# A change to a kernel

A Trainium2 kernel in Tile. Each change is traced through the code before it is run; then its result is given, and at the end why.

## The inputs

The reference program's inputs, by name, type and shape:

~~~text
x: float32 [6250, 64]
src: int32 [206250]
dst: int32 [206250]
edge_attr_64: float32 [206250, 64]
L0_gnn_W3: float32 [128, 64]
L0_gnn_b3: float32 [128]
L0_gnn_W4: float32 [64, 128]
L0_gnn_b4: float32 [64]
L2_gnn_mlp_w1: float32 [64, 64]
L2_gnn_mlp_b1: float32 [64]
L2_gnn_mlp_w2: float32 [64, 64]
L2_gnn_mlp_b2: float32 [64]
L2_gnn_Bw: float32 [64, 64]
L2_gnn_Bb: float32 [64]
L2_gnn_Cw: float32 [64, 64]
L2_gnn_Cb: float32 [64]
L2_gnn_pAw: float32 [64, 64]
L2_gnn_pAb: float32 [64]
L2_gnn_pBw: float32 [64, 64]
L2_gnn_pBb: float32 [64]
~~~

## The kernel

This version passes the check below. Parts that the changes do not touch are left out, as marked.

~~~python
from contextlib import ExitStack
import concourse.bass as bass
import concourse.tile as tile
from concourse import mybir
from concourse.masks import make_identity, make_lower_triangular
from concourse._compat import with_exitstack
F32 = mybir.dt.float32
BF16 = mybir.dt.bfloat16
FP16 = mybir.dt.float16
I32 = mybir.dt.int32
AF = mybir.ActivationFunctionType
OP = mybir.AluOpType
AX = mybir.AxisListType
P = 128
N = 6250
D = 64
NB = 49
NP = NB * P
CB = 7
NC = NB // CB
W = CB * P
E = 206250
J = 8
G = -(-E // (P * J))
EP = G * P * J
# ... lines 26 to 54 left out
):
    nc = tc.nc
    PSUM = bass.MemoryType.PSUM
    const = ctx.enter_context(tc.tile_pool(name="const", bufs=1))
    dram = ctx.enter_context(tc.tile_pool(name="dram", bufs=1, space=bass.MemoryType.DRAM))
    NA = NP * NP // L
    A = dram.tile([NA + P, L], F32, name="A")
    A_chunks = A[:NA, :].rearrange("(c p f) l -> c p (f l)", c=NC, p=P)
    lines = dram.tile([EP], I32, name="lines")
    sums = [dram.tile([NP + P, D], F32, name=f"sums{k}") for k in range(NT)]
    Vp_dram = dram.tile([NP, D], F32, name="Vp_dram")
    ident = const.tile([P, P], F32, name="ident")
# ... lines 67 to 76 left out
    eps = const.tile([P, 1], F32, name="eps")
# ... lines 78 to 80 left out
    X = const.tile([P, NB, D], F32, name="X")
    nc.scalar.dma_start(X, x.rearrange("(b p) f -> p b f", p=P))
    src_i = const.tile([P, G, J], I32, name="src_i")
    nc.sync.dma_start(src_i, src.rearrange("(g p j) -> p g j", p=P, j=J))
    dst_i = const.tile([P, G, J], I32, name="dst_i")
    nc.sync.dma_start(dst_i, dst.rearrange("(g p j) -> p g j", p=P, j=J))
    def column(v, copies, name):
        n = v.shape[0]
        t = const.tile([n * copies, 1], F32, name=name)
        for k in range(copies):
            nc.scalar.dma_start(t[k * n:(k + 1) * n, :], v.unsqueeze(1))
        return t
    def rows(v, name):
        t = const.tile([P, v.shape[0]], F32, name=name)
        nc.scalar.dma_start(t, v.partition_broadcast(P))
        return t
# ... lines 97 to 102 left out
    W3_sb = const.tile([P, D], F32, name="W3_sb")
    nc.scalar.dma_start(W3_sb, W3)
    W4_sb = const.tile([D, P], F32, name="W4_sb")
    nc.scalar.dma_start(W4_sb, W4)
    b3_c = column(b3, 1, "b3_c")
    b4_r = rows(b4, "b4_r")
# ... lines 109 to 127 left out
    W3T = const.tile([D, P], F32, name="W3T")
    W4T = const.tile([P, D], F32, name="W4T")
    deg_dst = const.tile([P, NB], F32, name="deg_dst")
# ... lines 131 to 139 left out
        ipool = ph.enter_context(tc.tile_pool(name="ipool", bufs=1))
# ... lines 141 to 174 left out
        nc.vector.scalar_tensor_tensor(line, s_lo, float(NB), s_hi, op0=OP.mult, op1=OP.add)
        nc.vector.scalar_tensor_tensor(line, chunk, float(NP - 1), line, op0=OP.mult, op1=OP.add)
        nc.vector.scalar_tensor_tensor(line, line, float(CB), d_hi, op0=OP.mult, op1=OP.add)
# ... lines 178 to 182 left out
        digits = {}
# ... lines 184 to 199 left out
            first = bw.tile([P, J, P], BF16, name="first")
            nc.vector.tensor_mul(first, eq, over_tiles)
            before = bw.tile([P, J], I32, name="before")
# ... lines 203 to 218 left out
                lo = bw.tile([P, J, P], BF16, name="lo")
                is_digit(lo, side + "_lo", g)
                hi = bw.tile([P, J, NB], BF16, name="hi")
# ... lines 222 to 227 left out
    node = ctx.enter_context(tc.tile_pool(name="node", bufs=1))
    stat = ctx.enter_context(tc.tile_pool(name="stat", bufs=2))
    def over_features(v, n=NB):
        return v.unsqueeze(2).to_broadcast([P, n, D])
    def over_blocks(v, n):
        return v.unsqueeze(1).to_broadcast([P, n, D])
    def inverse_root(deg, loops, name):
        t = node.tile([P, NB], F32, name=name)
        nc.vector.tensor_scalar(t, deg, float(loops), 1.0, op0=OP.add, op1=OP.max)
        nc.scalar.activation(t, t, AF.Sqrt)
        nc.vector.reciprocal(t, t)
        if not loops:
            some = stat.tile([P, NB], F32, name="some")
            nc.vector.tensor_scalar_min(some, deg, 1.0)
            nc.vector.tensor_mul(t, t, some)
        return t
    norm0 = inverse_root(deg_dst, 1, "norm0")
    norm1 = inverse_root(deg_src, 0, "norm1")
    norm3 = inverse_root(deg_dst, 0, "norm3")
    def normed(scale=None):
        m = stat.tile([P, NB], F32, name="m")
        nc.vector.tensor_reduce(m, X, axis=AX.X, op=OP.add)
        nc.vector.tensor_scalar_mul(m, m, 1.0 / D)
        H = node.tile([P, NB, D], F32, name="H")
        nc.vector.tensor_sub(H, X, over_features(m))
        q = node.tile([P, NB, D], F32, name="q")
        nc.vector.tensor_mul(q, H, H)
        v = stat.tile([P, NB], F32, name="v")
        nc.vector.tensor_reduce(v, q, axis=AX.X, op=OP.add)
        nc.scalar.activation(v, v, AF.Sqrt, bias=eps, scale=1.0 / D)
        nc.vector.reciprocal(v, v)
        nc.vector.scalar_tensor_tensor(H, H, 0.0, over_features(v), op0=OP.max, op1=OP.mult)
        if scale is None:
            return H, None
        U = node.tile([P, NB, D], F32, name="U", bufs=2)
        nc.vector.tensor_mul(U, H, over_features(scale))
        return H, U
    def blocks(c):
        return slice(c * CB, (c + 1) * CB)
    def to_features(pool, psum, t, c):
        p = psum.tile([D, W], F32, name="p_feat")
        for k in range(CB):
            nc.tensor.transpose(p[:, k * P:(k + 1) * P], t[:, c * CB + k, :], ident)
        o = pool.tile([D, W], F32, name="feat")
        nc.scalar.activation(o[:, :512], p[:, :512], AF.Copy)
        nc.vector.tensor_copy(o[:, 512:], p[:, 512:])
        return o
    def to_nodes(psum, t):
        p = psum.tile([P, CB, D], F32, name="p_node")
        for k in range(CB):
            nc.tensor.transpose(p[:, k, :], t[:, k * P:(k + 1) * P], ident[:D, :D])
        return p
# ... lines 280 to 287 left out
            p = psum.tile([D, 2, 512], F32, name="p_sum")
# ... lines 289 to 302 left out
            p = psum.tile([D, W], F32, name="p_sum")
# ... lines 304 to 306 left out
                    p_t = psum.tile([P, W], F32, name="p_t", bufs=2)
# ... lines 308 to 321 left out
    with ExitStack() as ph:
        apool = ph.enter_context(tc.tile_pool(name="apool", bufs=3))
        wpool = ph.enter_context(tc.tile_pool(name="wpool", bufs=2))
        H, U = normed(norm0)
        U2 = node.tile([P, NB, D], F32, name="U", bufs=2)
        with tc.tile_pool(name="ps0", bufs=1, space=PSUM) as psum:
            def hidden(c, y):
                z = wpool.tile([P, CB, D], F32, name="z")
                nc.vector.tensor_add(z, y, U[:, blocks(c), :])
                nc.vector.tensor_mul(z, z, over_features(norm0[:, blocks(c)], CB))
                zT = to_features(wpool, psum, z, 0)
                h = wpool.tile([P, W], F32, name="h")
                p_h = psum.tile([P, W], F32, name="p_h")
                for lo, hi in PIECES:
                    nc.tensor.matmul(p_h[:, lo:hi], W3T, zT[:, lo:hi], start=True, stop=True)
                    nc.scalar.activation(h[:, lo:hi], p_h[:, lo:hi], AF.Relu, bias=b3_c)
                p_v = psum.tile([P, CB, D], F32, name="p_node")
                for k in range(CB):
                    nc.tensor.matmul(p_v[:, k, :], h[:, k * P:(k + 1) * P], W4T,
                                     start=True, stop=True)
                nc.vector.tensor_mul(U2[:, blocks(c), :], p_v,
                                     over_features(norm0[:, blocks(c)], CB))
# ... lines 344 to 352 left out
        with tc.tile_pool(name="ps1", bufs=1, space=PSUM) as psum:
# ... lines 354 to 358 left out
        H, _ = normed()
        with tc.tile_pool(name="ps2", bufs=2, space=PSUM) as psum:
            for c in range(NC):
                hT = to_features(wpool, psum, H, c)
                aT = wpool.tile([D, W], F32, name="aT")
                for lo, hi in PIECES:
                    p_a = psum.tile([D, 512], F32, name="p_a")
# ... lines 366 to 368 left out
                p_v = psum.tile([P, CB, D], F32, name="p_v")
# ... lines 370 to 376 left out
    with ExitStack() as ph:
        mpool = ph.enter_context(tc.tile_pool(name="mpool", bufs=3))
        ps_a = ph.enter_context(tc.tile_pool(name="ps_a", bufs=1, space=PSUM))
        ps_b = ph.enter_context(tc.tile_pool(name="ps_b", bufs=2, space=PSUM))
        def fetch(g):
            v = mpool.tile([P, J, D], F32, name="v")
            for j in range(J):
                nc.gpsimd.indirect_dma_start(
                    out=v[:, j, :], out_offset=None, in_=Vp_dram[:, :],
                    in_offset=bass.IndirectOffsetOnAxis(ap=src_i[:, g, j:j + 1], axis=0))
            return v
        def messages(g, v):
# ... lines 389 to 426 left out
            first = mpool.tile([P, J, P], BF16, name="first")
            nc.vector.tensor_mul(first, eq, over_tiles)
            before = mpool.tile([P, J], I32, name="before")
# ... lines 430 to 438 left out
            for j in range(J):
                nc.gpsimd.indirect_dma_start(
                    out=sums[j % NT][:, :],
                    out_offset=bass.IndirectOffsetOnAxis(ap=idx[:, j:j + 1], axis=0),
# ... lines 443 to 448 left out
        total = node.tile([P, NB, D], F32, name="q")
# ... lines 450 to 464 left out
    with ExitStack() as ph:
        apool = ph.enter_context(tc.tile_pool(name="apool", bufs=3))
        wpool = ph.enter_context(tc.tile_pool(name="wpool", bufs=2))
        psum = ph.enter_context(tc.tile_pool(name="ps3", bufs=2, space=PSUM))
        H, U = normed(norm3)
        for layer in range(3):
            V = node.tile([P, NB, D], F32, name="U", bufs=2) if layer < 2 else None
            def propagated(c, y):
                z = wpool.tile([P, CB, D], F32, name="z")
                s3 = over_features(norm3[:, blocks(c)], CB)
                nc.vector.tensor_mul(z, y, s3)
                if V is not None:
                    nc.vector.tensor_mul(V[:, blocks(c), :], z, s3)
                h = H[:, blocks(c), :]
                nc.vector.tensor_add(h, h, z)
                if V is None:
                    o = X[:, blocks(c), :]
                    nc.vector.scalar_tensor_tensor(o, h, 0.25, o, op0=OP.mult, op1=OP.add)
                    lo, hi = c * W, min((c + 1) * W, N)
                    full = (hi - lo) // P
                    nc.sync.dma_start(
                        out[lo:lo + full * P, :].rearrange("(b p) f -> p b f", p=P),
                        o[:, :full, :])
                    if lo + full * P < hi:
                        nc.sync.dma_start(out[lo + full * P:hi, :], o[:hi - lo - full * P, full, :])
            gather(apool, wpool, psum, U, propagated)
            U = V
ET = mybir.EngineType
COUNT = mybir.dt.float8e4
K1 = EP // P
LOOK = 101
NS = K1 // LOOK * P
# ... lines 497 to 506 stand in the diff
def window(g):
    per = N / E
    lo = max(int(g * P * J * per) - DRIFT, 0) // QN
    hi = min(int((g + 1) * P * J * per) + DRIFT, NP - 1) // QN
    assert hi - lo < P // QN
    return lo
def halves(g):
    b, q = divmod(window(g), P // QN)
    return [(b, q, P // QN)] + [(b + 1, 0, q)] * (q > 0 and b + 1 < NB)
@with_exitstack
def fast(ctx, tc, bad, x, src, dst, edge_attr, W3, b3, W4, b4, w1, b1, w2, b2, Bw, Bb, Cw, Cb,
         pAw, pAb, pBw, pBb, out):
    nc = tc.nc
    PSUM = bass.MemoryType.PSUM
    const = ctx.enter_context(tc.tile_pool(name="const", bufs=1))
# ... lines 522 to 528 stand in the diff
    Vp_dram = dram.tile([NP, D], F32, name="Vp_dram")
    ident = const.tile([P, P], F32, name="ident")
    make_identity(nc, ident)
    ident_b = const.tile([P, P], BF16, name="ident_b")
    nc.vector.tensor_copy(ident_b, ident)
    twice = const.tile([P, D], F32, name="twice")
    nc.vector.tensor_add(twice, ident[:, :D], ident[:, D:])
    eps = const.tile([P, 1], F32, name="eps")
    nc.vector.memset(eps, EPS)
    def column(v, copies, name):
        n = v.shape[0]
        t = const.tile([n * copies, 1], F32, name=name)
        for k in range(copies):
            nc.scalar.dma_start(t[k * n:(k + 1) * n, :], v.unsqueeze(1))
        return t
    def rows(v, name):
        t = const.tile([P, v.shape[0]], F32, name=name)
        nc.scalar.dma_start(t, v.partition_broadcast(P))
        return t
    def diagonal(m, name, pool=const):
# ... lines 549 to 553 left out
    node = ctx.enter_context(tc.tile_pool(name="node", bufs=1, reuse_waits="tile"))
    stat = ctx.enter_context(tc.tile_pool(name="stat", bufs=2, reuse_waits="tile"))
    deg_dst = const.tile([P, NB], F32, name="deg_dst")
    missed = const.tile([P, 3], F32, name="missed")
    def blocks(c):
        return slice(c * CB, (c + 1) * CB)
    def over_features(v, n=CB):
        return v.unsqueeze(2).to_broadcast([P, n, D])
    def over_blocks(v, n):
        return v.unsqueeze(1).to_broadcast([P, n, D])
    def inverse_root(deg, loops, name):
        t = node.tile([P, NB], F32, name=name)
        nc.vector.tensor_scalar(t, deg, float(loops), 1.0, op0=OP.add, op1=OP.max)
        nc.scalar.activation(t, t, AF.Sqrt)
        nc.vector.reciprocal(t, t)
        if not loops:
            some = stat.tile([P, NB], F32, name="some")
            nc.vector.tensor_scalar_min(some, deg, 1.0)
            nc.vector.tensor_mul(t, t, some)
        return t
    def normed(h, X_c):
        m = stat.tile([P, CB], F32, name="m")
        nc.vector.tensor_reduce(m, X_c, axis=AX.X, op=OP.add)
        nc.vector.tensor_scalar_mul(m, m, 1.0 / D)
        nc.vector.tensor_sub(h, X_c, over_features(m))
        q = stat.tile([P, CB, D], F32, name="q")
        nc.vector.tensor_mul(q, h, h)
        v = stat.tile([P, CB], F32, name="v")
        nc.vector.tensor_reduce(v, q, axis=AX.X, op=OP.add)
        nc.scalar.activation(v, v, AF.Sqrt, bias=eps, scale=1.0 / D)
        nc.vector.reciprocal(v, v)
        nc.vector.scalar_tensor_tensor(h, h, 0.0, over_features(v), op0=OP.max, op1=OP.mult)
    def of_nodes(pool):
        return pool.tile([P, NB, 3, D], BF16, name="U3")
    def split(u, U3, c):
        u3 = U3[:, blocks(c), :, :]
        nc.scalar.activation(u3[:, :, 0, :], u, AF.Copy)
        r = stat.tile([P, CB, D], F32, name="r")
        nc.vector.tensor_sub(r, u, u3[:, :, 0, :])
        nc.scalar.activation(u3[:, :, 1, :], r, AF.Copy)
        nc.vector.tensor_sub(u3[:, :, 2, :], r, u3[:, :, 1, :])
    def add_whole(z, U3, c):
        u3 = U3[:, blocks(c), :, :]
        r = stat.tile([P, CB, D], F32, name="r")
        nc.vector.tensor_add(r, u3[:, :, 0, :], u3[:, :, 1, :])
        nc.vector.tensor_add(r, r, u3[:, :, 2, :])
        nc.vector.tensor_add(z, z, r)
    def to_features(pool, psum, t):
        o = pool.tile([D, W], F32, name="feat")
        for lo, hi in ((0, 4), (4, CB)):
            p = psum.tile([P, 512], F32, name="p_node")
            for k in range(lo, hi):
                nc.tensor.transpose(p[:D, (k - lo) * P:(k - lo + 1) * P], t[:, k, :], ident)
            nc.scalar.activation(o[:, lo * P:hi * P], p[:D, :(hi - lo) * P], AF.Copy)
        return o
    def to_nodes(psum, y, n):
        p = psum.tile([P, 512], F32, name="p_node").rearrange("p (b f) -> p b f", f=D)
        for k in range(n):
            nc.tensor.matmul(p[:, k, :], y[:, k * P:(k + 1) * P], twice, start=True, stop=True)
        return p[:, :n, :]
    def spread(p, U3, b, at_block, w, first=0, n=NB):
        for k in range(3):
            i = 3 * (b - first) + k
            half = i % 2
# ... lines 618 to 640 stand in the diff
            pair = dpool.tile([P, K1, 2], F32, name="pair")
            nc.vector.scalar_tensor_tensor(pair[:, :, 0], dst_i, float(NB), hi,
# ... lines 643 to 651 stand in the diff
        count = ipool.tile([P, 128, GQ], BF16, name="count")
        nc.gpsimd.iota(count, pattern=[[1, 128], [0, GQ]], base=0, channel_multiplier=0,
                       allow_small_or_imprecise_dtypes=True)
        turns = ipool.tile([P, 2 * NB, GQ], BF16, name="turns")
        nc.gpsimd.iota(turns, pattern=[[1, NB], [NB, 2], [0, GQ]], base=0, channel_multiplier=0,
                       allow_small_or_imprecise_dtypes=True)
        begin = ipool.tile([P, GC], F32, name="begin")
# ... lines 659 to 751 stand in the diff
                    for k in range(3):
                        less = rpool.tile([P, 9 * P], BF16, name="less", bufs=2)
# ... lines 754 to 851 stand in the diff
        nc.vector.tensor_mul(u, h, over_features(scale[:, blocks(c)]))
        split(u, U3, c)
    def gather(apool, wpool, psum, U3, then, beside=iter(())):
        zeros = wpool.tile([P, 6 * D], BF16, name="zeros", bufs=1)
        nc.vector.memset(zeros, 0.0)
        for c in range(NC):
            p = [psum.tile([P, 512], F32, name=f"p_acc{q}") for q in range(4)]
            for k in range(NC):
                t = apool.tile([P, CB, W], COUNT, name="piece")
                nc.sync.dma_start(t, A[c][:, blocks(k), :])
                for d in range(CB):
                    if k == 0 and d % 2 == 0:
                        nc.tensor.matmul(p[d // 2][:, :6 * D], ident_b, zeros,
                                         start=True, stop=False)
                    for b in range(CB):
                        nc.tensor.matmul(
                            p[d // 2][:, d % 2 * 3 * D:(d % 2 + 1) * 3 * D],
                            t[:, b, d * P:(d + 1) * P],
                            U3[:, k * CB + b, :, :].rearrange("p t f -> p (t f)"),
                            start=False, stop=(k == NC - 1 and b == CB - 1 and d in (1, 3, 5, 6)))
                for _ in range(2 - (c > 0 or k > 4)):
                    next(beside, None)
            z = wpool.tile([P, CB, D], F32, name="zg")
            for q in range(4):
                n = min(2, CB - 2 * q)
                nc.vector.tensor_reduce(
                    z[:, 2 * q:2 * q + n, :],
                    p[q][:, :n * 3 * D].rearrange("p (d t f) -> p d f t", t=3, f=D),
                    axis=AX.X, op=OP.add)
            then(c, z)
    def prepared(psum):
        cpool = apart.enter_context(tc.tile_pool(name="cpool", bufs=1, side="right", reuse_waits="tile"))
        before = ExitStack()
        tpool = before.enter_context(tc.tile_pool(name="tpool", bufs=1, side="right", reuse_waits="tile"))
# ... lines 886 to 889 left out
        BC = cpool.tile([P, 4 * D], F32, name="BC")
# ... lines 891 to 894 left out
        bias = tpool.tile([1, 4, 2, D], F32, name="bias")
# ... lines 896 to 902 left out
        GH = G // 2
# ... lines 904 to 907 left out
        def row(i):
            rows_i.append(tpool.tile([GH, P, J], I32, name="rows_i", bufs=2))
# ... lines 910 to 912 left out
        for _ in range(6):
# ... lines 914 to 949 left out
        nc.vector.tensor_scalar(off, rel, float(P), None, op0=OP.is_ge)
# ... lines 951 to 963 left out
        count = cpool.tile([P, P, J], BF16, name="count")
        nc.gpsimd.iota(count, pattern=[[1, P], [0, J]], base=0, channel_multiplier=0,
                       allow_small_or_imprecise_dtypes=True)
# ... lines 967 to 970 left out
    with ExitStack() as ph:
        wpool = ph.enter_context(tc.tile_pool(name="wpool", bufs=2, reuse_waits="tile"))
        values = []
        with tc.tile_pool(name="apool", bufs=7, reuse_waits="tile") as apool, \
                tc.tile_pool(name="ps1", bufs=1, space=PSUM, reuse_waits="tile") as psum:
# ... lines 976 to 988 left out
        U3 = values[0]
# ... lines 990 to 993 left out
        with tc.tile_pool(name="apool", bufs=8, reuse_waits="tile") as apool, \
                tc.tile_pool(name="ps2", bufs=1, space=PSUM, reuse_waits="tile") as psum:
            def turned(c, z):
# ... lines 997 to 1000 left out
                p_h = psum.tile([P, 512], F32, name="p_node")
# ... lines 1002 to 1007 left out
                p_a = psum.tile([P, 512], F32, name="p_a")
# ... lines 1009 to 1012 left out
                p_v = psum.tile([P, 8, D], F32, name="p_v")
# ... lines 1014 to 1024 left out
    late = ctx.enter_context(tc.tile_pool(name="late", bufs=1, reuse_waits="tile"))
    H = late.tile([P, NB, D], F32, name="H")
    U3 = of_nodes(node)
    part = ctx.enter_context(tc.tile_pool(name="part", bufs=1, reuse_waits="tile"))
    Y = part.tile([P, CS, CW], F32, name="Y")
    piece_pool = ctx.enter_context(tc.tile_pool(name="piece_pool", bufs=3, reuse_waits="tile"))
    with ExitStack() as ph:
        cpool, w1_d, w2_d, b1_c, b2_c, BC, BC_b, ones, src_g, lane, own, count = made.pop()
        mpool = ph.enter_context(tc.tile_pool(name="mpool", bufs=3, reuse_waits="tile"))
        ps_a = ph.enter_context(tc.tile_pool(name="ps_a", bufs=1, space=PSUM, reuse_waits="tile"))
# ... lines 1035 to 1064 left out
            p = ps_a.tile([P, 4, P], F32, name="p_sum", bufs=2)
# ... lines 1066 to 1070 left out
                junk = mpool.tile([P, 4 * P], BF16, name="junk", bufs=1)
# ... lines 1072 to 1078 left out
            p = ps_a.tile([P, 512], F32, name="p_sum", bufs=2)
# ... lines 1080 to 1101 left out
        read = []
# ... lines 1103 to 1129 left out
        of = [{} for _ in range(G)]
# ... lines 1131 to 1176 left out
            to = of[g]["to"] = mpool.tile([P, P, J], BF16, name="to")
# ... lines 1178 to 1243 left out
        with tc.manual_schedule(engines={ET.PE, ET.Activation, ET.DVE}):
# ... lines 1245 to 1260 left out
    with ExitStack() as ph:
        apool = ph.enter_context(tc.tile_pool(name="apool", bufs=6, reuse_waits="tile"))
        wpool = ph.enter_context(tc.tile_pool(name="wpool", bufs=2, reuse_waits="tile"))
        psum = ph.enter_context(tc.tile_pool(name="ps4", bufs=1, space=PSUM, reuse_waits="tile"))
        upool = ph.enter_context(tc.tile_pool(name="upool", bufs=1, reuse_waits="tile"))
# ... lines 1266 to 1295 left out
                    p = psum.tile([P, 512], F32, name="p_sum", bufs=2)
# ... lines 1297 to 1305 left out
    with tc.tile_pool(name="verdict", bufs=1) as verdict:
# ... lines 1307 to 1321 left out
    arrays, args = {}, []
# ... lines 1323 to 1335 left out
~~~

## The check

Each version is built for the chip and then run in the instruction-level simulator with its race detector on. The run must end, and the outputs must be finite and agree with the reference within bounds. A version can fail by a data race, a semaphore race, a deadlock, NaN or inf, wrong values, a read of memory that it has not written, or a refusal by the build. The simulator fills memory that was never written with NaN and refuses most reads of bytes that still belong to an earlier tile. Tile gives a tile its slot at its first write; tiles of one tag take their slots in the order in which the code first writes them, while other ready work may be reordered; a deadlock over slots is found when the kernel is built. The race detector takes semaphore waits and drains, with what follows from them, as order. Queue order serves between TensorE's matmuls and transposes, except in the row-tile case below; on another engine it does not order a compute instruction's write after an earlier compute instruction's read, whatever the distance. It also counts as data races, when nothing orders them, two engines on one PSUM bank and 32-partition quadrant, reads included; two matmuls from different row tiles of one tiling mode into one bank and quadrant; and two Pool instructions in which different Q7 cores both read or both write the same 16 partitions, the cores being counted from each operand's start partition. A wait on an engine's compute instruction covers its earlier compute instructions. Most reads of SBUF or PSUM bytes last written under another tensor's name are refused, padding included.

## Change 1, to the kernel above

~~~diff
--- before.py
+++ after.py
@@ -497,10 +497,11 @@
 SW = 128
 NG = NP // 2
 GC = -(-NG // P)
-GB = 16
+GB = 32
 GQ = 2
 CW = 448
 CS = NP // CW
+OF_CHUNK = ((0, 4), (4, CB))
 SG = 8
 QN = 32
 DRIFT = 32
@@ -522,7 +523,8 @@
     dram = ctx.enter_context(tc.tile_pool(name="dram", bufs=1, space=bass.MemoryType.DRAM))
     A = [dram.tile([P, NB, W], COUNT, name=f"A{c}") for c in range(NC)]
     def strip_of(s, bs):
-        return A[s // 2][:, bs, s % 2 * CW:(s % 2 + 1) * CW]
+        lo, hi = OF_CHUNK[s % 2]
+        return A[s // 2][:, bs, lo * P:hi * P]
     pairs = dram.tile([EP + 512, 2], F32, name="pairs")
     looks = dram.tile([NS], F32, name="looks")
     degs = dram.tile([GC * 2 * P], F32, name="degs")
@@ -618,23 +620,37 @@
             nc.tensor.matmul(p[half * D:(half + 1) * D, :w], U3[:, b, k, :], at_block,
                              start=(i < 2), stop=(i >= 3 * n - 2))
     X = node.tile([P, NB, D], F32, name="X")
-    nc.scalar.dma_start(X, x.rearrange("(b p) f -> p b f", p=P))
     apart = ctx.enter_context(ExitStack())
     early = ExitStack()
     early_pool = early.enter_context(tc.tile_pool(name="early_pool", bufs=1, reuse_waits="tile"))
-    with ExitStack() as ph:
+    def first_stage(ph):
         ipool = ph.enter_context(tc.tile_pool(name="ipool", bufs=1, reuse_waits="tile"))
-        with ExitStack() as first:
-            dpool = first.enter_context(tc.tile_pool(name="dpool", bufs=1, reuse_waits="tile"))
+        rpool = ph.enter_context(tc.tile_pool(name="rpool", bufs=3, reuse_waits="tile"))
+        spool = ph.enter_context(tc.tile_pool(name="spool", bufs=3, side="right", reuse_waits="tile"))
+        psum = ph.enter_context(tc.tile_pool(name="ps0", bufs=1, space=PSUM, reuse_waits="tile"))
+        WS = OF_CHUNK[0][1] * P
+        def new_strip():
+            return spool.tile([P, NB, WS], COUNT, name="strip")
+        near = new_strip().rearrange("p b w -> p (b w)")[:, :4 * NS].bitcast(F32)
+        with tc.tile_pool(name="dpool", bufs=1, reuse_waits="tile") as dpool:
+            none = dpool.tile([1, 2 * 512], F32, name="none")
+            nc.vector.memset(none, float(2 ** 22))
             dst_i = dpool.tile([P, K1], I32, name="dst_i")
             nc.sync.dma_start(dst_i, dst.rearrange("(p k) -> p k", p=P))
             src_i = dpool.tile([P, K1], I32, name="src_i")
-            nc.scalar.dma_start(src_i, src.rearrange("(p k) -> p k", p=P))
+            nc.sync.dma_start(src_i, src.rearrange("(p k) -> p k", p=P))
+            nc.scalar.dma_start(X, x.rearrange("(b p) f -> p b f", p=P))
             look = dpool.tile([P, NS // P], F32, name="look")
             nc.vector.tensor_scalar(
                 look, dst_i.rearrange("p (i l) -> p i l", l=LOOK)[:, :, 0], float(NB), None,
                 op0=OP.mult)
             nc.sync.dma_start(looks.rearrange("(p i) -> p i", p=P), look)
+            nc.sync.dma_start(near, looks.partition_broadcast(P))
+            assert EP - E < K1
+            beyond = dpool.tile([P, 1], F32, name="beyond")
+            nc.vector.tensor_scalar(beyond, ident[:, P - 1:P], float(2 ** 16), None, op0=OP.mult)
+            pads = dst_i[:, K1 - (EP - E):]
+            nc.vector.tensor_scalar(pads, pads, beyond, None, op0=OP.add)
             hi = dpool.tile([P, K1], I32, name="hi")
             nc.vector.tensor_scalar(hi, src_i, 7, None, op0=OP.logical_shift_right)
             nc.vector.tensor_scalar(src_i, src_i, P - 1, None, op0=OP.bitwise_and)
@@ -643,9 +659,16 @@
                                            op0=OP.mult, op1=OP.add)
             nc.vector.tensor_copy(pair[:, :, 1], src_i)
             nc.sync.dma_start(pairs[:EP, :].rearrange("(p k) t -> p k t", p=P), pair)
-            none = dpool.tile([1, 2 * (EP + 512 - E)], F32, name="none")
-            nc.vector.memset(none, float(2 ** 22))
-            nc.sync.dma_start(pairs[E:, :].rearrange("(o e) t -> o (e t)", o=1), none)
+            nc.sync.dma_start(pairs[EP:, :].rearrange("(o e) t -> o (e t)", o=1), none)
+        W3_sb = ipool.tile([P, P], F32, name="W3_sb")
+        for k in range(2):
+            nc.scalar.dma_start(W3_sb[:, k * D:(k + 1) * D], W3)
+        W4_sb = ipool.tile([D, P], F32, name="W4_sb")
+        nc.scalar.dma_start(W4_sb, W4)
+        b3_c = column(b3, 1, "b3_c")
+        b4_r = rows(b4, "b4_r")
+        W3T = const.tile([P, P], F32, name="W3T")
+        W4T = const.tile([P, D], F32, name="W4T")
         start_of = ipool.tile([P, GC], F32, name="start_of")
         nc.gpsimd.iota(start_of, pattern=[[2 * NB * P, GC]], base=0, channel_multiplier=2 * NB,
                        allow_small_or_imprecise_dtypes=True)
@@ -659,93 +682,125 @@
         begin_i = ipool.tile([P, GC], I32, name="begin_i")
         exact_i = ipool.tile([P, GC], I32, name="exact_i")
         junk = ipool.tile([P, P], F32, name="junk")
-        looked = ExitStack()
-        npool = looked.enter_context(tc.tile_pool(name="npool", bufs=1, reuse_waits="tile"))
-        near = npool.tile([P, NS], F32, name="near")
-        nc.sync.dma_start(near, looks.partition_broadcast(P))
-        for c0, c1 in ((0, 3), (3, 10), (10, GC)):
-            for c in range(c0, c1):
-                w = min(max(int(c * 2 * P * E / N / LOOK) - 22, 0), NS - SW)
-                nc.vector.tensor_scalar(junk, near[:, w:w + SW], start_of[:, c:c + 1],
-                                        float(w - 1), op0=OP.is_lt, op1=OP.add,
-                                        accum_out=begin[:, c:c + 1])
+        key = ipool.tile([P, 2, GC * P], BF16, name="key")
+        below = ipool.tile([P, 3, GC], F32, name="below")
+        opool = ph.enter_context(tc.tile_pool(name="opool", bufs=2, reuse_waits="tile"))
+        wpool = ph.enter_context(tc.tile_pool(name="wpool", bufs=1, reuse_waits="tile"))
+        H0 = of_nodes(early_pool).rearrange("p b t f -> p (b t f)").bitcast(F32)[
+            :, :NB * D].rearrange("p (b f) -> p b f", f=D)
+        parts = {}
+        def centred(c):
+            h, X_c = H0[:, blocks(c), :], X[:, blocks(c), :]
+            m = stat.tile([P, CB], F32, name="m")
+            nc.vector.tensor_reduce(m, X_c, axis=AX.X, op=OP.add)
+            nc.vector.tensor_scalar_mul(m, m, 1.0 / D)
+            nc.vector.tensor_sub(h, X_c, over_features(m))
+            parts["q", c] = stat.tile([P, CB, D], F32, name="q")
+            nc.scalar.activation(parts["q", c], h, AF.Square)
+        def deviation(c):
+            v = parts["v", c] = stat.tile([P, CB], F32, name="v")
+            nc.vector.tensor_reduce(v, parts.pop(("q", c)), axis=AX.X, op=OP.add)
+            nc.scalar.activation(v, v, AF.Sqrt, bias=eps, scale=1.0 / D)
+        def scaled(c):
+            h, v = H0[:, blocks(c), :], parts.pop(("v", c))
+            nc.vector.reciprocal(v, v)
+            nc.vector.scalar_tensor_tensor(h, h, 0.0, over_features(v), op0=OP.max, op1=OP.mult)
+        def scanned(c):
+            w = min(max(int(c * 2 * P * E / N / LOOK) - 22, 0), NS - SW)
+            nc.vector.tensor_scalar(junk, near[:, w:w + SW], start_of[:, c:c + 1],
+                                    float(w - 1), op0=OP.is_lt, op1=OP.add,
+                                    accum_out=begin[:, c:c + 1])
+        def begun_at(c0, c1):
             nc.vector.tensor_scalar(begin[:, c0:c1], begin[:, c0:c1], float(LOOK), 0.0,
                                     op0=OP.mult, op1=OP.max)
             nc.vector.tensor_copy(begin_i[:, c0:c1], begin[:, c0:c1])
-        looked.close()
-        rpool = ph.enter_context(tc.tile_pool(name="rpool", bufs=3, reuse_waits="tile"))
-        opool = ph.enter_context(tc.tile_pool(name="opool", bufs=2, reuse_waits="tile"))
-        spool = ph.enter_context(tc.tile_pool(name="spool", bufs=3, side="right", reuse_waits="tile"))
-        wpool = ph.enter_context(tc.tile_pool(name="wpool", bufs=1, reuse_waits="tile"))
-        key = ipool.tile([P, 2, GC * P], BF16, name="key")
-        below = ipool.tile([P, 3, GC], F32, name="below")
-        W3_sb = wpool.tile([P, D], F32, name="W3_sb")
-        nc.scalar.dma_start(W3_sb, W3)
-        W4_sb = wpool.tile([D, P], F32, name="W4_sb")
-        nc.scalar.dma_start(W4_sb, W4)
-        b3_c = column(b3, 1, "b3_c")
-        b4_r = rows(b4, "b4_r")
-        W3T = const.tile([D, P], F32, name="W3T")
-        W4T = const.tile([P, D], F32, name="W4T")
-        with ExitStack() as ps:
-            psum = ps.enter_context(tc.tile_pool(name="ps0", bufs=1, space=PSUM, reuse_waits="tile"))
-            p = psum.tile([P, SG, P], F32, name="p_a", bufs=2)
-            nc.tensor.transpose(p[:D, 0, :], W3_sb, ident)
-            nc.vector.tensor_copy(W3T, p[:D, 0, :])
-            p = psum.tile([P, SG, P], F32, name="p_a", bufs=2)
-            nc.tensor.transpose(p[:, 0, :D], W4_sb, ident[:D, :D])
-            nc.vector.tensor_copy(W4T, p[:, 0, :D])
-            H0 = ipool.tile([P, NB, D], F32, name="H0")
-            for c in range(NC):
-                normed(H0[:, blocks(c), :], X[:, blocks(c), :])
-            NQ = CW // 2 // GB
-            strips = {0: spool.tile([P, NB, CW], COUNT, name="strip")}
-            def build(s, q):
-                at = (s * CW // 2) + q * GB
-                lo = opool.tile([P, GB // GQ, 128, GQ], BF16, name="lo")
-                hd = opool.tile([P, GB // GQ, 2 * NB, GQ], BF16, name="hd")
-                for t, of, k in ((hd, turns, 0), (lo, count, 1)):
-                    nc.vector.tensor_tensor(
-                        t, of.unsqueeze(1).to_broadcast(t.shape),
-                        key[:, k, at:at + GB].rearrange("p (h j) -> p h j", j=GQ)
-                        .unsqueeze(2).to_broadcast(t.shape),
-                        op=OP.is_equal)
-                for r in range(GB // SG):
-                    p = psum.tile([P, SG, P], F32, name="p_a", bufs=2)
-                    for j in range(SG):
-                        g = r * SG + j
-                        nc.tensor.matmul(p[:, j, :2 * NB], lo[:, g // GQ, :, g % GQ],
-                                         hd[:, g // GQ, :, g % GQ], start=True, stop=True)
-                    col = 2 * (q * GB + r * SG)
-                    nc.scalar.activation(
-                        strips[s][:, :, col:col + 2 * SG].rearrange("p b (j l) -> p b j l", l=2),
-                        p[:, :, :2 * NB].rearrange("p j (b l) -> p b j l", l=2), AF.Copy,
-                        saturate=False)
-            for c in range(GC):
-                near2 = rpool.tile([P, LOOK, 2], F32, name="near2")
+        def portions(s):
+            lo, hi = OF_CHUNK[s % 2]
+            return (hi - lo) * P // 2 // (2 * SG)
+        strips = {}
+        def one_hots(s, q, n):
+            at = (s // 2 * W + OF_CHUNK[s % 2][0] * P) // 2 + q * 2 * SG
+            lo = opool.tile([P, GB // GQ, 128, GQ], BF16, name="lo")
+            hd = opool.tile([P, GB // GQ, 2 * NB, GQ], BF16, name="hd")
+            for t, of, k in ((hd, turns, 0), (lo, count, 1)):
+                t = t[:, :n * SG]
+                nc.vector.tensor_tensor(
+                    t, of.unsqueeze(1).to_broadcast(t.shape),
+                    key[:, k, at:at + n * 2 * SG].rearrange("p (h j) -> p h j", j=GQ)
+                    .unsqueeze(2).to_broadcast(t.shape),
+                    op=OP.is_equal)
+            return s, q, n, lo, hd
+        def placed(s, q, n, lo, hd):
+            if q == 0:
+                strips[s] = new_strip()
+            for r in range(2 * n):
+                p = psum.tile([P, SG, P], F32, name="p_a", bufs=2)
+                for j in range(SG):
+                    g = r * SG + j
+                    nc.tensor.matmul(p[:, j, :2 * NB], lo[:, g // GQ, :, g % GQ],
+                                     hd[:, g // GQ, :, g % GQ], start=True, stop=True)
+                col = 2 * (q * 2 + r) * SG
+                nc.scalar.activation(
+                    strips[s][:, :, col:col + 2 * SG].rearrange("p b (j l) -> p b j l", l=2),
+                    p[:, :, :2 * NB].rearrange("p j (b l) -> p b j l", l=2), AF.Copy,
+                    saturate=False)
+                if r % 2:
+                    if q + n == portions(s) and r == 2 * n - 1:
+                        lo_, hi_ = OF_CHUNK[s % 2]
+                        nc.sync.dma_start(strip_of(s, slice(0, NB)),
+                                          strips[s][:, :, :(hi_ - lo_) * P])
+                    yield
+        def whole(s, q):
+            for _ in placed(*one_hots(s, q, 1)):
+                pass
+        fill = [(0.4, scanned, c) for c in range(3, 10)] + [(0.3, begun_at, 3, 10)]
+        fill += [(0.4, scanned, c) for c in range(10, GC)] + [(0.3, begun_at, 10, GC)]
+        norms = []
+        for c in range(NC + 2):
+            norms += [(1.4, centred, c)] * (c < NC)
+            norms += [(0.6, deviation, c - 1)] * (0 <= c - 1 < NC)
+            norms += [(0.8, scaled, c - 2)] * (c >= 2)
+        for _, f, *args in norms[:3]:
+            f(*args)
+        fill += norms[3:]
+        for c in range(3):
+            scanned(c)
+        begun_at(0, 3)
+        near_of, run_of, digits_of, credit, singles = {}, {}, {}, 0.0, 0
+        for i in range(GC + 6):
+            if i < GC:
+                near_of[i] = rpool.tile([P, LOOK, 2], F32, name="near2")
                 nc.gpsimd.indirect_dma_start(
-                    out=near2.rearrange("p e t -> p (e t)"), out_offset=None, in_=pairs[:, :],
-                    in_offset=bass.IndirectOffsetOnAxis(ap=begin_i[:, c:c + 1], axis=0))
+                    out=near_of[i].rearrange("p e t -> p (e t)"), out_offset=None, in_=pairs[:, :],
+                    in_offset=bass.IndirectOffsetOnAxis(ap=begin_i[:, i:i + 1], axis=0))
+            if 0 <= i - 1 < GC:
+                c = i - 1
                 n = rpool.tile([P, 1], F32, name="n")
-                nc.vector.tensor_scalar(junk[:, :LOOK], near2[:, :, 0], start_of[:, c:c + 1], 0.0,
+                nc.vector.tensor_scalar(junk[:, :LOOK], near_of.pop(c)[:, :, 0],
+                                        start_of[:, c:c + 1], 0.0,
                                         op0=OP.is_lt, op1=OP.add, accum_out=n)
                 nc.vector.tensor_add(exact_i[:, c:c + 1], begin[:, c:c + 1], n)
-            for c in range(GC):
-                run = rpool.tile([P, P, 2], F32, name="run")
+            if 0 <= i - 2 < GC:
+                c = i - 2
+                run_of[c] = rpool.tile([P, P, 2], F32, name="run")
                 nc.gpsimd.indirect_dma_start(
-                    out=run.rearrange("p e t -> p (e t)"), out_offset=None, in_=pairs[:, :],
+                    out=run_of[c].rearrange("p e t -> p (e t)"), out_offset=None, in_=pairs[:, :],
                     in_offset=bass.IndirectOffsetOnAxis(ap=exact_i[:, c:c + 1], axis=0))
-                digits = rpool.tile([P, 2, P], BF16, name="digits")
+            if 0 <= i - 4 < GC:
+                c = i - 4
+                run = run_of.pop(c)
+                digits = digits_of[c] = rpool.tile([P, 2, P], BF16, name="digits")
                 nc.vector.tensor_scalar(digits[:, 0, :], run[:, :, 0], start_of[:, c:c + 1], None,
                                         op0=OP.subtract)
                 nc.scalar.activation(digits[:, 1, :], run[:, :, 1], AF.Copy)
+            if 0 <= i - 5 < GC:
+                c = i - 5
                 p = psum.tile([P, 1024], BF16, name="p_dig")
+                digits = digits_of.pop(c)
                 for k in range(2):
                     nc.tensor.transpose(p[:, k * P:(k + 1) * P], digits[:, k, :], ident_b)
                 nc.vector.tensor_copy(key[:, :, c * P:(c + 1) * P],
                                       p[:, :2 * P].rearrange("p (k s) -> p k s", k=2))
-                if 0 <= c - 3 < NQ:
-                    build(0, c - 3)
                 if c % 9 == 8 or c == GC - 1:
                     c0 = c // 9 * 9
                     p = psum.tile([P, 512], F32, name="p_node")
@@ -754,98 +809,151 @@
                         nc.vector.tensor_scalar(
                             less[:, :(c + 1 - c0) * P], key[:, 0, c0 * P:(c + 1) * P],
                             float(k * NB), None, op0=OP.is_lt)
-                        for i in range(c0, c + 1):
-                            nc.tensor.matmul(p[:, k * 9 + i - c0:k * 9 + i - c0 + 1],
-                                             less[:, (i - c0) * P:(i - c0 + 1) * P],
+                        for i_ in range(c0, c + 1):
+                            nc.tensor.matmul(p[:, k * 9 + i_ - c0:k * 9 + i_ - c0 + 1],
+                                             less[:, (i_ - c0) * P:(i_ - c0 + 1) * P],
                                              count[:, 1, 0:1], start=True, stop=True)
                     nc.vector.tensor_copy(
                         below[:, :, c0:c + 1],
                         p[:, :27].rearrange("p (k i) -> p k i", k=3)[:, :, :c + 1 - c0])
-            deg = ipool.tile([P, 2, GC], F32, name="deg")
-            nc.vector.tensor_sub(deg, below[:, 1:, :], below[:, :2, :])
-            nc.vector.tensor_reduce(missed[:, 0:1], deg.rearrange("p l c -> p (l c)"), axis=AX.X,
-                                    op=OP.add)
-            by_col = ipool.tile([GC, P, 2], F32, name="by_col")
-            p = psum.tile([P, 512], F32, name="p_node")
+            credit += 1.4
+            while credit > 0:
+                cost, f, *args = fill.pop(0) if fill else (2.0, whole, 0, singles)
+                singles += f is whole
+                f(*args)
+                credit -= cost
+        assert singles <= portions(0) and not fill
+        deg = ipool.tile([P, 2, GC], F32, name="deg")
+        nc.vector.tensor_sub(deg, below[:, 1:, :], below[:, :2, :])
+        nc.vector.tensor_reduce(missed[:, 0:1], deg.rearrange("p l c -> p (l c)"), axis=AX.X,
+                                op=OP.add)
+        by_col = ipool.tile([GC, P, 2], F32, name="by_col")
+        p = psum.tile([P, 512], F32, name="p_node")
+        for k in range(2):
+            nc.tensor.transpose(p[:GC, k * P:(k + 1) * P], deg[:, k, :], ident)
+        nc.vector.tensor_copy(by_col, p[:GC, :2 * P].rearrange("c (l p) -> c p l", l=2))
+        nc.sync.dma_start(degs.rearrange("(c e) -> c e", c=GC),
+                          by_col.rearrange("c p l -> c (p l)"))
+        by_block = ipool.tile([NB, P], F32, name="by_block")
+        nc.sync.dma_start(by_block, degs[:NP].rearrange("(b p) -> b p", p=P))
+        jobs = [(s, q) for s in range(CS) for q in range(portions(s))][singles:]
+        for _ in range(2 + len(jobs) % 2):
+            whole(*jobs.pop(0))
+        p = psum.tile([P, SG, P], F32, name="p_a", bufs=2)
+        nc.tensor.transpose(p[:, 0, :], W3_sb, ident)
+        nc.vector.tensor_copy(W3T, p[:, 0, :])
+        p = psum.tile([P, SG, P], F32, name="p_a", bufs=2)
+        nc.tensor.transpose(p[:, 0, :D], W4_sb, ident[:D, :D])
+        nc.vector.tensor_copy(W4T, p[:, 0, :D])
+        p = psum.tile([P, 512], F32, name="p_node")
+        nc.tensor.transpose(p[:, :NB], by_block, ident[:NB, :NB])
+        nc.vector.tensor_copy(deg_dst, p[:, :NB])
+        norm0 = inverse_root(deg_dst, 1, "norm0")
+        U3 = of_nodes(node)
+        zs = {}
+        units = [(c, d0, min(2, hi - d0), (c * CB + d0 + min(2, hi - d0)) * P // 2 // (2 * SG),
+                  2 * c + k)
+                 for c in range(NC) for k, (lo, hi) in enumerate(OF_CHUNK)
+                 for d0 in range(lo, hi, 2)]
+        finished = []
+        def convolve():
+            for c, d0, m, upto, s in units:
+                yield upto
+                lo = OF_CHUNK[s % 2][0]
+                if c not in zs:
+                    zs[c] = wpool.tile([P, CB, D], F32, name="z", bufs=2) if c < NC - 1 else \
+                        early_pool.tile([P, CB, D], F32, name="z")
+                at = c * CB + d0
+                p = psum.tile([P, 512], F32, name="p_sum", bufs=2)
+                nc.tensor.matmul(p[:, :m * 3 * D], ident_b,
+                                 U3[:, at:at + m, :, :].rearrange("p b t f -> p (b t f)"),
+                                 start=True, stop=False)
+                for b in range(NB):
+                    for d in range(m):
+                        nc.tensor.matmul(
+                            p[:, d * 3 * D:(d + 1) * 3 * D],
+                            strips[s][:, b, (d0 - lo + d) * P:(d0 - lo + d + 1) * P],
+                            U3[:, b, :, :].rearrange("p t f -> p (t f)"),
+                            start=False, stop=(b == NB - 1 and d == m - 1))
+                        if (b, d) != (NB - 1, m - 1):
+                            yield upto
+                nc.vector.tensor_reduce(
+                    zs[c][:, d0:d0 + m, :],
+                    p[:, :m * 3 * D].rearrange("p (d t f) -> p d f t", t=3, f=D),
+                    axis=AX.X, op=OP.add)
+                if d0 + m == CB:
+                    finished.append(c)
+        steps = convolve()
+        state = {"upto": next(steps), "done": 0}
+        total = NB * NB
+        def sums(n, built):
+            while n > 0 and state["upto"] <= built:
+                state["upto"] = next(steps, 10 ** 9)
+                state["done"] += 1
+                n -= 1
+        def hidden(c, wpool, psum):
+            z = zs[c]
+            nc.vector.tensor_mul(z, z, over_features(norm0[:, blocks(c)]))
+            yield
+            p_t = psum.tile([P, 512], F32, name="p_node")
+            for k in range(4):
+                b = min(2 * k, CB - 2)
+                nc.tensor.transpose(p_t[:, k * P:(k + 1) * P],
+                                    z[:, b:b + 2, :].rearrange("p b f -> p (b f)"), ident)
+            zT = wpool.tile([P, 512], F32, name="feat")
+            nc.scalar.activation(zT, p_t, AF.Copy)
+            yield
+            h = wpool.tile([P, 2, 512], F32, name="h")
             for k in range(2):
-                nc.tensor.transpose(p[:GC, k * P:(k + 1) * P], deg[:, k, :], ident)
-            nc.vector.tensor_copy(by_col, p[:GC, :2 * P].rearrange("c (l p) -> c p l", l=2))
-            nc.sync.dma_start(degs.rearrange("(c e) -> c e", c=GC),
-                              by_col.rearrange("c p l -> c (p l)"))
-            by_block = ipool.tile([NB, P], F32, name="by_block")
-            nc.sync.dma_start(by_block, degs[:NP].rearrange("(b p) -> b p", p=P))
-            p = psum.tile([P, 512], F32, name="p_node")
-            nc.tensor.transpose(p[:, :NB], by_block, ident[:NB, :NB])
-            nc.vector.tensor_copy(deg_dst, p[:, :NB])
-            norm0 = inverse_root(deg_dst, 1, "norm0")
-            norm3 = inverse_root(deg_dst, 0, "norm3")
-            U3 = of_nodes(node)
-            for c in range(NC):
-                u = wpool.tile([P, CB, D], F32, name="z", bufs=2)
-                nc.vector.tensor_mul(u, H0[:, blocks(c), :], over_features(norm0[:, blocks(c)]))
-                split(u, U3, c)
-            V3 = of_nodes(early_pool)
-            y = {}
-            def convolve(s, strip):
-                p = psum.tile([P, 512], F32, name="p_sum", bufs=2)
-                for q in range(NQ):
-                    for b in range(q * NB // NQ, (q + 1) * NB // NQ):
-                        if b == NB - 1:
-                            for d in range(s * CW // P, -(-(s + 1) * CW // P)):
-                                lo_, hi_ = max(d * P, s * CW), min((d + 1) * P, (s + 1) * CW)
-                                for k in range(3):
-                                    nc.tensor.matmul(
-                                        p[k % 2 * D:(k % 2 + 1) * D, lo_ - s * CW:hi_ - s * CW],
-                                        U3[:, d, k, :], ident_b[:, lo_ - d * P:hi_ - d * P],
-                                        start=False, stop=False)
-                        spread(p, U3, b, strip[:, b, :], CW)
+                p_h = psum.tile([P, 512], F32, name="p_node")
+                nc.tensor.matmul(p_h, W3T[k * D:(k + 1) * D, :], zT[k * D:(k + 1) * D, :],
+                                 start=True, stop=True)
+                nc.scalar.activation(h[:, k, :], p_h, AF.Relu, bias=b3_c)
+                yield
+            p_v = psum.tile([P, 512], F32, name="p_node").rearrange("p (b f) -> p b f", f=D)
+            for b in range(CB):
+                k, q = (b % 2, b // 2) if b < CB - 1 else (1, 3)
+                nc.tensor.matmul(p_v[:, b, :], h[:, k, q * P:(q + 1) * P], W4T,
+                                 start=True, stop=True)
+                if b == CB // 2:
                     yield
-                if s % 2 == 0:
-                    y[s // 2] = (wpool if s < CS - 2 else early_pool).tile([P, W], F32, name="y")
-                nc.scalar.activation(y[s // 2][:, s % 2 * CW:(s % 2 + 1) * CW], p[:, :CW], AF.Copy)
-            def hidden(c, wpool, psum):
-                z = wpool.tile([P, CB, D], F32, name="z", bufs=2)
-                nc.vector.tensor_mul(z, to_nodes(psum, y[c], CB),
-                                     over_features(norm0[:, blocks(c)]))
-                yield
-                zT = to_features(wpool, psum, z)
-                yield
-                h = wpool.tile([P, W], F32, name="h")
-                for lo_, hi_ in ((0, 512), (512, W)):
-                    p_h = psum.tile([P, 512], F32, name="p_node")
-                    nc.tensor.matmul(p_h[:, :hi_ - lo_], W3T, zT[:, lo_:hi_], start=True, stop=True)
-                    nc.scalar.activation(h[:, lo_:hi_], p_h[:, :hi_ - lo_], AF.Relu, bias=b3_c)
-                    yield
-                p_v = psum.tile([P, 512], F32, name="p_node").rearrange("p (b f) -> p b f", f=D)
-                for k in range(CB):
-                    nc.tensor.matmul(p_v[:, k, :], h[:, k * P:(k + 1) * P], W4T,
-                                     start=True, stop=True)
-                yield
-                u = wpool.tile([P, CB, D], F32, name="z", bufs=2)
-                nc.vector.tensor_mul(u, p_v[:, :CB, :], over_features(norm0[:, blocks(c)]))
-                split(u, V3, c)
-            beside = []
-            for s in range(CS):
-                if s:
-                    strips[s] = spool.tile([P, NB, CW], COUNT, name="strip")
-                strip = strips[s]
-                for q in range(NQ):
-                    if s:
-                        build(s, q)
-                    if s == 1 and q < NQ // 2:
-                        continue
-                    for steps in beside * (2 if s == 1 else 1):
-                        next(steps, None)
-                for steps in beside:
-                    for _ in steps:
-                        pass
-                nc.sync.dma_start(strip_of(s, slice(0, NB)), strip)
-                beside = [convolve(s, strip)]
-                if s and s % 2 == 0:
-                    beside.append(hidden(s // 2 - 1, wpool, psum))
-            for steps in beside:
-                for _ in steps:
-                    pass
+            nc.vector.tensor_mul(z, p_v[:, :CB, :], over_features(norm0[:, blocks(c)]))
+            yield
+            split(z, V3, c)
+        built = portions(0) * CS // 2 + portions(1) * CS // 2 - len(jobs)
+        ready = one_hots(*jobs[0], 2)
+        for c in range(NC):
+            u = wpool.tile([P, CB, D], F32, name="z", bufs=2)
+            nc.vector.tensor_mul(u, H0[:, blocks(c), :], over_features(norm0[:, blocks(c)]))
+            split(u, U3, c)
+            sums(2 * CB + (c == 0), built)
+        V3 = of_nodes(early_pool)
+        norm3 = inverse_root(deg_dst, 0, "norm3")
+        layers, at = [], 0
+        for k in range(0, len(jobs), 2):
+            coming = one_hots(*jobs[k + 2], 2) if k + 2 < len(jobs) else None
+            for _ in placed(*ready):
+                built += 1
+                at += 1
+                left = max(len(jobs) + 5 - at, 1)
+                sums(-(-(total - state["done"]) // left), built)
+                while finished and finished[0] < NC - 1:
+                    layers.append(hidden(finished.pop(0), wpool, psum))
+                if at % 3 == 0 and layers and next(layers[0], "end") == "end":
+                    layers.pop(0)
+            ready = coming
+        while state["done"] < total:
+            sums(14, built)
+            if layers and next(layers[0], "end") == "end":
+                layers.pop(0)
+        for steps_ in layers:
+            for _ in steps_:
+                pass
+        assert state["upto"] == 10 ** 9 and built == NP // 2 // (2 * SG)
+        return norm0, norm3, V3, b4_r, hidden
+    with ExitStack() as ph, tc.manual_schedule(
+            engines={ET.PE, ET.DVE, ET.Activation, ET.Pool}):
+        norm0, norm3, V3, b4_r, hidden = first_stage(ph)
     def normed_and_split(h, U3, c, scale):
         normed(h, X[:, blocks(c), :])
         u = stat.tile([P, CB, D], F32, name="u")
~~~

### Trace

1. Hunks in order.
 - Constants: `GB = 32`, and `OF_CHUNK` splits a chunk of 7 blocks into 4 and 3.
 - `strip_of`: slices of 512 or 384 columns of `A[c]`.
 - Stage opening: `first_stage(ph)`; `near` becomes a view of a `strip` tile; pads are marked inside `dst_i`; `pairs[EP:]` gets `none`.
 - Weights: `W3_sb` doubled to [P, P], `W3T` [P, P].
 - Scan: `centred`/`deviation`/`scaled`/`scanned`/`begun_at`, with `H0` as a view of the `early_pool` tag `U3`.
 - Building: `one_hots`, `placed`, `whole`; tags `lo`, `hd`, `p_a`, `strip`.
 - The loop over `GC + 6` with `credit`.
 - The tail: `convolve` as a generator, `sums`, `hidden`, `U3`, `V3`, all under `manual_schedule` for PE, DVE, Activation and Pool.

2. Numbers. G = 202, EP = 206848, K1 = 1616, NS = 2048, NP = 6272, GC = 25. `portions(0)` = 16 and `portions(1)` = 12; 7·16 + 7·12 = 196 = 3136/16, which matches the last assert. PSUM: `p_a` 2 banks × 2, `p_dig` 1, `p_node` 1, `p_sum` 2, which is 8 in all.

3. Space. Visible bytes per partition, rounded to 32:
 - const 2368, node 31808, stat 11328, early_pool 20608;
 - ipool 17856, rpool 11808, opool 28928, wpool 9728, spool 75264.

 The sum is 209696 against about 208 KiB usable. `dpool` (about 36.5 KB) lies where opool and wpool (38656) come later. It fits on what is printed; const and node tiles in left-out lines could eat some of the roughly 3100 left.

4. Pads. EP − E = 598 < 1616, so all pads lie in partition 127. `beyond` is 65536 there and 0 elsewhere. A pad key is at least 65536·49 = 3.2 million, above every `start_of` (at most about 313600) and below 2^24, so fp32 stays exact. `pairs[:EP]` and `pairs[EP:]` do not overlap, and all 512 tail rows are written from 1024 floats. Closed by `float(2 ** 16)`.

5. Are `begin_i` columns written before the gathers read them? `begun_at(0, 3)` precedes the loop. Each trip gives 1.4 credit. Trip 0 pops four scans and trip 1 three, so `begun_at(3, 10)` comes no later than trip 2, and trip 3 reads column 3. The 15 scans that follow and the second `begun_at` end near trip 6; column 10 is read at trip 10. The order holds.

6. Rotation. `run_of[c]` is made at trip c + 2 and read at c + 4: three live, three buffers. `near2` and `digits` have at most two live. `q` and `v` in `stat` have two live, since `deviation(c-1)` comes after `centred(c)` and before `centred(c+1)`, and `scaled(c-2)` comes after `deviation(c-1)` and before `deviation(c)`. None of these tags can block.

7. Singles. Fill costs about 25.6 of 43.4 credit, so about 9 `whole` calls run and the assert passes. Call q reads `key` columns from 16q, at most 144, that is c ≤ 1, written by trip 6. Then `jobs` has 187 left, three more are taken, 184 remain, and `built` = 12. Pairs begin at q = 12 and stay within one strip, as 16 and 12 are even.

8. `convolve`, run by hand. `"upto": next(steps)` runs the generator to its first `yield upto`; no matmul is emitted. Unit 0 is c = 0, d0 = 0, m = 2, upto = 8, and 8 ≤ 12, so `sums` may advance. Each later `next` emits one matmul of the b, d loop (the first also emits the identity matmul) and yields. So n calls emit indices 0 to n − 1, with b = index // 2. The total agrees: 49·49 = 2401 calls for 2401 matmuls.

9. Which `U3` blocks exist when those matmuls are emitted? The loop is `split(u, U3, c)` then `sums(2 * CB + (c == 0), built)`. `split` writes only `U3[:, blocks(c), :, :]`: for c = 0, blocks 0 to 6. The call at c = 0 has n = 15, so indices 0 to 14 are emitted. Index 14 is b = 7, d = 0, with operand `U3[:, b, :, :]`, block 7. Block 7 is first written by `split(u, U3, 1)`, which is traced later.

10. Does the starting `next` perhaps use up the extra call? No: it was made when `state` was built, outside `sums`. With 14 calls the indices 0 to 13 would end exactly at b = 6. At c = 1, 14 calls emit indices 15 to 28, and 28 is b = 14, which belongs to c = 2. The overrun repeats at c = 2, 3, 4 and 5; at c = 6 the unit ends at index 97, and the gate 16 > 12 stops the remaining call.

11. Can a dependency save it? Tile orders a read after writes recorded before it. None covers block 7 at that point; the later `split` is ordered after the read. So the matmul is not moved behind it. `U3 = of_nodes(node)` is the first tile of that tag in `node`, and no printed line fills its block 7 beforehand. The slot is already given by the c = 0 split, so the matmul goes ahead on bytes that hold the fill.

12. Remaining places, briefly. Strip 3 reuses strip 0's slot when `built` reaches 44. About 32 portions are then placed, at roughly 11 sums each on top of 98, so near 450 against the 196 that strip 0 needs: no slot cycle. The z tags: `zs[0]` is first written at the 98th call, after `u` of c = 6, so the order holds. A `hidden` takes 7 advances at every third portion, 21 portions against 28 per chunk, which keeps z moving.

13. `hidden` writes `p_h` twice into one `p_node` buffer, from row tiles at partitions 0 and 64. The second tile's first write, its matmul, must await the first's release by the ACT `Relu`, so the two matmuls are not concurrent. In `p_v`, b = 6 takes (1, 3), which matches the transpose of blocks 5 and 6. `V3` takes `H0`'s slot after its last read in the U loop. Uses of `strip_of` and `CW` in later left-out lines cannot be judged here.

14. Weighing. The space sum is tight but fits as printed. The read in step 9 is certain on every schedule: the fifteenth sum of unit 0 takes block 7 of `U3` before anything has written it. The forecast is a refused read of never-written memory; were it not refused, the same bytes would bring NaN into `p_sum`. No earlier fault was found.

Verdict before the run: it reads memory that it has not written, or goes out of bounds (chance of passing: 4 in 100).

### Result

The version read memory that it had not written, or went out of bounds.

~~~text
RuntimeError: Attempt to read data for sbuf tensor U3_1139 (id: 197) accessed memory that's uninitialized
~~~

## Trying a fix

Step 9 found it: the uninitialized tensor `U3_1139` is the tile `U3`, and `sums(2 * CB + (c == 0), built)` runs one matmul into block 7. Dropping the `(c == 0)` term keeps each chunk's 14 sums within its split blocks.

~~~diff
--- before.py
+++ after.py
@@ -927,5 +927,5 @@
             nc.vector.tensor_mul(u, H0[:, blocks(c), :], over_features(norm0[:, blocks(c)]))
             split(u, U3, c)
-            sums(2 * CB + (c == 0), built)
+            sums(2 * CB, built)
         V3 = of_nodes(early_pool)
         norm3 = inverse_root(deg_dst, 0, "norm3")
~~~

After chunk c, 14(c + 1) sums have been emitted, so the highest block read is 7c + 6, which `split` has just written. The 98th sum ends unit 0 after the last `u`, and 98 is also where the gate stopped before, so later counts and the order of the `z` tiles stay as they were. No tile grows. What remains is a second fault behind the first, in the tail or in left-out users of `strip_of` and `hidden`. Chance of passing: 88 in 100.

The patched version passed the check.

The run confirms that fourteen sums per chunk keep unit 0 behind the splits, and that no other fault lay behind the first in this check; the patched version was not run on a chip. The patch cures the fault: each read of `U3` now follows its write. It gives up nothing of the planned overlap beyond one early matmul at c = 0. The printed code shows no other place to mend.

## Why change 1 failed

The deciding rule comes from the code's trace order and from the refusal of unwritten bytes: a read is ordered after the writes recorded before it, never after one traced later. Before the change, the loop that splits `U3` ran over all chunks before `convolve` was first advanced, so every block was filled.

A chip would be harmed too (not run): the matmul would accumulate whatever the slot held into `p_sum`, and the later `split` cannot mend that sum.

The trace in hindsight. Steps 8 to 11 decided it, and they hold. The counts were recomputed and hold: 196 portions, nine singles, 184 jobs left, `built` = 12, 2401 calls, 209696 bytes.

Step 3's margin rested partly on left-out const and node tiles, and step 13 left later uses of `strip_of` and `CW` open. The repair touches neither sizes nor those lines, and the patched version passed, so the build and the check accept both; the same holds for the slot cycle tested in step 12. Step 11 relied on how Tile records dependencies; the message agrees with it. No second fault showed.

To carry over. Where a generator of matmuls is advanced by counted calls between the writes of its operand, count the indices emitted after each write, including any starting `next`, and compare the last index's block with the last block filled.
